# A change to a kernel

A Trainium2 kernel in raw Bass. Each change is traced through the code before it is run; then its result is given, and at the end why.

## The inputs

From the reference program:

~~~python
kernel_name = 'mk_vit_tower_d1_tok_img512_r4_ed41d7'
~~~

The reference program's inputs, by name, type and shape:

~~~text
x: float32 [64, 2, 104, 104]
L0_tok_gamma: float32 [10, 104, 104]
L0_tok_beta: float32 [10, 104, 104]
L0_tok_W: float32 [128, 10, 8, 8]
L0_tok_b: float32 [128]
L0_attn_Wqkv: float32 [1536, 128]
L0_attn_Wout: float32 [128, 512]
L0_attn_bout: float32 [128]
L0_attn_proj: float32 [64, 64]
L0_ffn_Wg: float32 [128, 8]
L0_ffn_W: float32 [8, 128, 512]
L0_ffn_V: float32 [8, 128, 512]
L0_ffn_W2: float32 [8, 512, 128]
~~~

## The kernel

This version passes the check below. Parts that the changes do not touch are left out, as marked.

~~~python
from contextlib import ExitStack
import numpy as np
import concourse.bass as bass
from concourse import mybir
F32 = mybir.dt.float32
F32R = mybir.dt.float32r
U32 = mybir.dt.uint32
I32 = mybir.dt.int32
ALU = mybir.AluOpType
ACT = mybir.ActivationFunctionType
AX_X = mybir.AxisListType.X
B, C, S = 64, 2, 104
PATCH, HALF = 8, 4
NP1 = S // PATCH
NP2 = NP1 + 1
TOK = NP1 * NP1
D = 128
HEADS, DH, NF = 8, 64, 64
F, E = 512, 8
NTOK = B * TOK
GI = 8
NG = B // GI
R0, R1 = GI * NP1, GI * NP2
NPAIR = B // 2
PT = 2 * TOK
NCH, HEAD = 3, 128
TAIL = TOK - HEAD
COLS, ROWS = divmod(HEAD, NP1)
PLACES = [run for i in range(2) for run in (
    (i, 0, i, 0, COLS, 0, NP1), (i, COLS * NP1, i, COLS, 1, 0, ROWS),
    (2, 64 * i, i, COLS, 1, ROWS, NP1 - ROWS), (2, 64 * i + NP1 - ROWS, i, COLS + 1, NP1 - COLS - 1, 0, NP1))]
QW = 2 * HEAD + 64 + TAIL + 1
NTRASH = 4 * 128
# ... lines 34 to 36 left out
NSTAT = 5 * C * S * S
TT = 256
CAP = NTOK + TT
TILES_E = -(-NTOK // TT)
# ... lines 41 to 48 stand in the diff
    SEG[_k] = (_o, _o + _n)
# ... lines 50 to 55 stand in the diff
        return c[:, SEG[k][0]:SEG[k][1]]
    p = np.arange(128)
    seg("ident")[:] = np.eye(128)
    same = (p[:R1, None] // NP2 == np.arange(R1)[None] // NP2) / NSTAT
    seg("sel44")[:R1] = same
    seg("sel0")[:R1, :R0] = (p[:R1, None] // NP2 == np.arange(R0)[None] // NP1) / NSTAT
    edge = ((p % NP2 == 0) | (p % NP2 == NP2 - 1)).astype(np.float32)
    seg("wab")[:, 0] = 5 - 2 * edge
    seg("wab")[:, 1] = edge - 2
    for h in range(HEADS):
        for r in (0, 32, 64, 96):
            seg("selr")[r + h, h * NF:(h + 1) * NF] = 1
        seg("e127")[D - 1, h * HEADS + h] = 1
    seg("iota8")[:] = np.arange(8)
# ... lines 70 to 85 left out
def at_least(eng, sem, value):
    if not (isinstance(value, int) and value <= 0):
        eng.wait_ge(sem, value)
def wait_alone(eng, met, *waits):
    waits = [(q, v if isinstance(v, int) else eng.to_reg(v)) for q, v in waits]
    eng.wait_ge(*met)
    for q, v in waits:
        at_least(eng, q, v)
def build(nc, x, gamma, beta, convw, convb, wqkv, wout, bout, proj, wg, ffw, ffv, ffw2, const, out):
    with ExitStack() as ctx:
        cst = ctx.enter_context(nc.sbuf_tensor("cst", [128, NKEPT], F32))
        counts = ctx.enter_context(nc.sbuf_tensor("counts", [128, E], F32))
        table = ctx.enter_context(nc.sbuf_tensor("table", [1, NT, 3], I32))
        wv_all = ctx.enter_context(nc.sbuf_tensor("wv_all", [128, E, 2, F], F32))
        sorted_rows = nc.dram_tensor("sorted_rows", [E * CAP + TT + NTRASH, RW], F32, kind="Internal").ap()
        bank = [ctx.enter_context(nc.psum_tensor(f"bank{i}", [128, 512], F32)) for i in range(8)]
        tokens(nc, x, gamma, beta, convw, convb, wqkv, wout, bout, proj, wg, ffw, ffv, ffw2, const, out, cst, counts, table,
               wv_all, sorted_rows, bank)
def tokens(nc, x, gamma, beta, convw, convb, wqkv, wout, bout, proj, wg, ffw, ffv, ffw2, const, out, cst, counts, table,
               wv_all, sorted_rows, bank):
    with ExitStack() as ctx:
        def sb(name, shape, dt=F32):
            return ctx.enter_context(nc.sbuf_tensor(name, shape, dt))
        def sem(name):
            return ctx.enter_context(nc.semaphore(name))
        def K(k):
            return cst[:, SEG[k][0]:SEG[k][1]]
        ident, ones, tri = K("ident"), K("ones"), K("tri")
# ... lines 114 to 120 left out
        wct = sb("wct", [128, 5, D])
        wqp = sb("wqp", [128, 2, HEADS * NF], F32R)
        wkp = sb("wkp", [128, 2, HEADS * NF], F32R)
        pick_head = sb("pick_head", [104, 4, 128], F32R)
        wvo = sb("wvo", [128, HEADS, D + HEADS])
        wg_sb = sb("wg_sb", [128, E])
        bout_sb = sb("bout_sb", [128, 1])
        convb_sb = sb("convb_sb", [128, 1])
# ... lines 129 to 141 left out
        braw = attn[0:5 * NP1, 0:C * PATCH * S].rearrange("p (c k x) -> p c k x", c=C, k=PATCH)
# ... lines 143 to 147 left out
        ident_gate = sb("ident_gate", [128, D + E])
# ... lines 149 to 163 left out
        before = sb("before", [128, NCH + 1, E], F32R)
        whole_numbers = sb("whole_numbers", [128, 2, 128], F32R)
# ... lines 166 to 176 left out
        with ExitStack() as images:
            def sb_image(name, shape):
                return images.enter_context(nc.sbuf_tensor(name, shape, F32))
# ... lines 180 to 194 left out
        graw = big[0:5 * NP1, 0:C * PATCH * S].rearrange("p (c k x) -> p c k x", c=C, k=PATCH)
        patched = [wv_all[0:5 * NP1].rearrange("p e m f -> p (e m f)")[:, C * PATCH * S * t:C * PATCH * S * (t + 1)]
# ... lines 197 to 199 left out
        def s(name):
            if name not in S_:
                S_[name] = sem(name)
            return S_[name]
        o = 5 * C * PATCH * S
        wc_raw = big[:, o:o + 640].rearrange("p (g k) -> p g k", g=5)
        wo_raw = big[:, o + 640:o + 1152].rearrange("p (j e) -> p j e", j=4)
        pj_raw = big[0:NF, o + 1152:o + 1280].rearrange("p (t d) -> p t d", t=2)
        pjT = big[:, o + 1280:o + 1408]
        woT = big[:, o + 1408:o + 2432].rearrange("p (j h n) -> p j h n", j=4, h=2)
        bT = big[:, o + 2432:o + 3277].rearrange("p (g x y) -> p g x y", g=5, y=NP1)
        selr = big[:, o + 3789:o + 4301]
        wv_c = big[:, o + 3277:o + 3789].rearrange("p (j d) -> p j d", j=4)
        qkv_raw = xrow_all[:, 0:12 * D].rearrange("p (t j d) -> p t j d", t=3, j=4)
# ... lines 214 to 227 left out
        def steps(eng, step):
# ... lines 229 to 246 left out
        setup_met = (s("const_in"), 16)
        def load_rows(eng, g):
            for b in range(GI):
                img = x[bass.ds(GI * g + b, 1)].rearrange("b c y x -> (b c) y x")
                eng.dma_start(raw0[NP1 * b:NP1 * (b + 1)], img.rearrange("c (y k) x -> y c k x", k=PATCH)
                              ).then_inc(s("raw0_in"), 16)
        def load_inner(eng, g, images_):
            for b in images_:
# ... lines 255 to 260 stand in the diff
                eng.dma_start(raw44[p0:R1:NP2, :, k0:k0 + HALF], imgs[:, :, y0:y0 + HALF]).then_inc(s("raw_in"), 16)
        pad = K("padrow").rearrange("p (a n) -> p a n", a=2)
        def pad_ends(eng, of_experts):
            for e in of_experts:
                r = eng.value_load(ends[0:1, e:e + 1], min_val=e * CAP, max_val=e * CAP + NTOK)
                eng.dma_start(sorted_rows[bass.ds(r, TT)].rearrange("(a p) n -> p a n", a=2), pad).then_inc(s("pads_out"), 16)
        @block.sync
# ... lines 268 to 295 stand in the diff
                    sp.wait_ge(s("gamma_mm"), 2)
                    sp.wait_ge(s("beta_mm"), 2)
                    for e in range(E):
                        sp.dma_start(wv_all[:, e, 0], ffw[e]).then_inc(s("weights_in"), 16)
# ... lines 300 to 304 left out
                if c:
                    m = n - 2
                    sp.wait_ge(s("h2_copied"), m + 1)
                    image = out[bass.ds(m * PT, PT)].rearrange("(i y x) d -> i x y d", i=2, y=NP1)
# ... lines 309 to 319 left out
            sp.wait_ge(s("pads_out"), 16 * (1 + E))
# ... lines 321 to 324 left out
        def _(pe):
            def image_stats(G):
                pe.wait_ge(s("part_ready"), G + 1)
                at_least(pe, s("front_evac"), NPIECE * G)
                pe.matmul(image_sum[:, 0:2], K("sel44")[0:R1], part[:, 0:2], start=True, stop=True)
                pe.matmul(image_sum[:, 2:4], K("sel0")[0:R1], part[:, 0:2], start=True, stop=True
                          ).then_inc(s("imgstat_done"), 1)
            def front_piece(G, f, at_bank=0, ahead=0):
                pe.wait_ge(s("norm_done"), 3 * G + 2 + max(1 - kind for kind, _, _ in PIECES[f]))
                pe.wait_ge(s("pads_normal"), 2 * (G + 1))
                at_least(pe, s("front_evac"), NPIECE * G + f - ahead)
                if f == 0:
                    pe.wait_ge(s("imgstat_read"), G + 1)
                at = 0
                for kind, px0, w in PIECES[f]:
                    src, rows = ((nrm0, R0), (nrm44, R1))[kind]
                    for px in range(px0, px0 + w):
                        t = pe.transpose(bank[at_bank][:, at:at + rows], src[:, px], ident[0:rows, 0:rows])
                        at += rows
                t.then_inc(s("front_t"), 1)
            def turn_maps(o_, t, half):
                for px in range(*HALVES[half]):
                    at = 5 * NP1 * (px - HALVES[half][0])
# ... lines 348 to 403 stand in the diff
                def front(i):
                    if fr and k in TURN and TURN[k][i] is not None:
                        front_piece(g + 1, TURN[k][i])
                def broadcast(j):
                    pe.matmul(bank[(7, 1)[j % 2]][:, 0:PT + 2], pick_head[:, j], rparts[0:104].rearrange("p i t -> p (i t)"),
                              start=True, stop=True).then_inc(s("bc_done"), 1)
                def k_tokens(j):
                    products(bank[4 + j % 2][:, :], lambda a_: xT[:, pb, a_, 128 * j:128 * j + 128], lambda a_: wkp[:, a_]
                             ).then_inc(s("k_mm"), 1)
                def q_feature(j):
                    products(bank[4 + j % 2][:, 0:QW], lambda a_: wqp[:, a_, 128 * j:128 * j + 128],
                             lambda a_: xT[:, pb, a_, 0:QW]).then_inc(s("q_mm"), 1)
                def rank():
# ... lines 417 to 420 left out
                        pe.wait_ge(s("h2_copied"), n - 2)
                        pe.wait_ge(s("logit_read"), n - 2)
                    pe.matmul(ranks[:, :], whole_numbers[:, 0], before[:].rearrange("p c e -> p (c e)"), start=True, stop=False)
                    pe.matmul(ranks[:, 0:NCH * E], whole_numbers[:, 1], both[:].rearrange("p c e -> p (c e)"), start=False, stop=True
# ... lines 425 to 430 stand in the diff
                    pe.wait_ge(s("rank_squares"), 2)
                    pe.wait_ge(s("gate_centred"), 1)
                if b:
                    pe.wait_ge(s("xT_low"), mb + 1)
# ... lines 435 to 437 left out
                if c:
# ... lines 439 to 441 left out
                    for j in range(4):
                        for hf, first in enumerate(FIRST):
# ... lines 444 to 464 left out
                if a:
                    pe.wait_ge(s("h1_ready"), n + 1)
                    at_least(pe, s("h2_copied"), n - 2)
                    at_least(pe, s("logit_read"), n - 2)
# ... lines 469 to 474 stand in the diff
                front(0)
                if c:
                    broadcast(1)
                for j in range(NCH):
# ... lines 479 to 490 left out
                    pe.wait_ge(s("x_ones"), mb + 1)
                    pe.wait_ge(s("k_exp"), NCH * mb + 1)
                    at_least(pe, s("m_evac"), 4 * mb)
                    context_head(pb, 0)
# ... lines 495 to 500 stand in the diff
                        pe.wait_ge(s("qn_done"), 4 * mc + 4)
                        for j in range(4):
                            t = pe.matmul(bank[7][:, TOK * i:TOK * i + TOK], mm[:, pc, i, j, 0:D],
# ... lines 504 to 541 left out
            def transpose_tokens(src, done):
                for ch in range(NCH):
                    t = pe.transpose(bank[3][:, 128 * ch:128 * ch + 128], src(ch), ident)
                t.then_inc(done, 1)
# ... lines 546 to 561 left out
            steps(pe, step)
            expert_tensor(pe)
        @block.vector
        def _(ve):
            ve.memset(raw44[:, 0], 0.0).then_inc(s("pads_zero"), 1)
            ve.memset(pjT, 0.0).then_inc(s("setup_zero"), 1)
            ve.memset(woT, 0.0).then_inc(s("setup_zero"), 1)
            ve.memset(h1T[:, :, 2 * HEAD:], 0.0)
            ve.memset(zeros, 0.0).then_inc(s("setup_zero"), 1)
            ve.memset(mm[:, :, :, :, D + HEADS:], 0.0).then_inc(s("sums_zero"), 1)
            ve.wait_ge(s("setup_zero"), 3)
            for p in range(2):
                for a_ in range(2):
# ... lines 575 to 583 stand in the diff
            ve.tensor_reduce(colsum[:, 1:2], edges[:].rearrange("p r e x -> p (r e x)"), AX_X, ALU.add).then_inc(s("colsum_ready"), 1)
            def image_parts(G):
                ve.wait_ge(s("colsum_ready"), 4 * (G + 1))
                sums = colsum[:].rearrange("p (s e) -> p e s", e=2)
                ve.tensor_scalar(part[:, 2:4], sums[:, 0], K("wab")[0:R1, 0:1], None, ALU.mult).then_inc(s("part_a"), 1)
                ve.wait_ge(s("part_a"), G + 1)
                at_least(ve, s("imgstat_done"), G)
                ve.scalar_tensor_tensor(out=part[:, 0:2], in0=sums[:, 1], scalar=K("wab")[0:R1, 1:2], in1=part[:, 2:4],
                                        op0=ALU.mult, op1=ALU.add).then_inc(s("part_ready"), 1)
            def image_var(G):
                ve.wait_ge(s("imgstat_done"), G + 1)
                ve.tensor_copy(imgstat[:], image_sum[:, :].rearrange("p (l s) -> p l s", l=2)).then_inc(s("imgstat_read"), 1)
                ve.wait_ge(s("imgstat_read"), G + 1)
                ve.tensor_tensor(imgtmp[:], imgstat[:, :, 0], imgstat[:, :, 0], ALU.mult).then_inc(s("mean_squared"), 1)
                ve.wait_ge(s("mean_squared"), G + 1)
                ve.tensor_tensor(imgvar[:], imgstat[:, :, 1], imgtmp[:], ALU.subtract).then_inc(s("imgvar_ready"), 1)
            def image_shift(G):
                ve.wait_ge(s("imgrstd_ready"), G + 1)
                ve.scalar_tensor_tensor(out=imgshift[:], in0=imgstat[:, :, 0], scalar=-1.0, in1=imgrstd[:],
                                        op0=ALU.mult, op1=ALU.mult).then_inc(s("imgshift_ready"), 1)
                ve.wait_ge(s("imgshift_ready"), G + 1)
                for at, lo in ((0, 0), (NP2 - 1, HALF)):
                    ve.tensor_copy(nrm44[:, at].rearrange("p (k i) -> p k i", i=PATCH)[:, :, lo:lo + HALF],
# ... lines 607 to 630 stand in the diff
                for kind, px0, w in PIECES[f]:
                    n_ = (NP1, NP2)[kind]
                    src = bank[at_bank][:, at:at + GI * n_ * w].rearrange("p (x b y) -> p x b y", x=w, b=GI)
                    at += GI * n_ * w
                    for q, dy, dx in ([(0, 0, 0)] if kind == 0 else [(1, 1, 0), (2, 1, 1), (3, 0, 0), (4, 0, 1)]):
                        lo, hi = max(px0 - dx, 0), min(px0 + w - dx, NP1)
                        if lo >= hi:
                            continue
                        i0 = lo + dx - px0
                        dst = patches[:, par, q].rearrange("p b (x y) -> p x b y", y=NP1)
                        t = ve.tensor_tensor(dst[:, lo:hi], src[:, i0:i0 + hi - lo, :, dy:dy + NP1],
                                             gam[:, q, lo:hi].unsqueeze(2).to_broadcast([128, hi - lo, GI, NP1]), ALU.mult)
                t.then_inc(s("front_evac"), 1)
            def norm_stats(src, which, m, stat, agg):
                for ch in range(NCH):
                    ve.bn_stats(bns[:, which, ch], src(ch)).then_inc(stat, 1)
                wait_alone(ve, setup_met, (stat, NCH * m + NCH))
                for ch in range(NCH):
                    ve.bn_aggr(mv[:, which, ch], bns[:, which, ch]).then_inc(agg, 1)
# ... lines 650 to 677 stand in the diff
                half = lambda off: 2 * g + (k + off) // 2
                def front(i):
                    if fr and k in TURN and TURN[k][i] is not None:
                        if TURN[k][i] == 0:
                            at_least(ve, s("conv_done"), 4 * g)
                        front_piece(g + 1, TURN[k][i], 1 - par)
                def normalise(j):
                    ve.wait_ge(s("bc_done"), 4 * mc + j + 1)
                    q = qf[:, pc, j].rearrange("p (i t) -> p i t", i=2)
                    ve.tensor_tensor(q, q, bank[(7, 1)[j % 2]][:, 0:PT + 2].rearrange("p (i t) -> p i t", i=2)[:, :, 0:TOK],
                                     ALU.mult).then_inc(s("qn_done"), 1)
                def scaled_gaps():
                    ve.wait_ge(s("ln2_rstd"), md + 1)
                    ve.tensor_tensor(gaps[:], gap[:], rstd[:, 1], ALU.mult).then_inc(s("gap_ready"), 1)
# ... lines 692 to 699 left out
                if c:
                    ve.wait_ge(s("d8_done"), mc + 1)
                    ve.tensor_scalar(dsum[:], bank[7][:, 0:PART], 1e-6, None, ALU.add).then_inc(s("dsum_ready"), 1)
# ... lines 703 to 727 left out
                if a:
                    ve.wait_ge(s("conv_done"), n + 1)
                    at_least(ve, s("h2t_done"), n - 3)
                    for part, tok in ((heads, slice(0, HEAD)), (tails, slice(HEAD, TOK))):
                        t = ve.tensor_tensor(part(h1T[:, k]), by_image(bank[1][:, 0:PT])[:, :, tok],
                                             cbeta[:, tok].unsqueeze(1).to_broadcast([128, 2, tok.stop - tok.start]), ALU.add)
# ... lines 734 to 736 left out
                if fr and k == 1:
                    image_shift(g + 1)
                if c:
                    normalise(0)
# ... lines 741 to 746 stand in the diff
                if c:
                    normalise(2)
                if a:
                    ve.wait_ge(s("ln1_rstd"), n + 1)
                    at_least(ve, s("g_done"), 2 * (n - 1))
                    for ch in range(NCH):
                        t = ve.tensor_scalar(xtok[:, pc, ch], bank[2][:, D * ch:D * ch + D], mv[:, 0, ch, 0:1],
                                             rstd[:, 0, ch:ch + 1], ALU.subtract, ALU.mult)
# ... lines 755 to 759 left out
                front(1)
                if a:
                    ve.wait_ge(s("xt_done"), n + 1)
                    ve.memset(xtok[:, pc, :, D - 1:D], 1.0).then_inc(s("x_ones"), 1)
# ... lines 764 to 769 stand in the diff
                    ve.wait_ge(s("out_done"), mc + 1)
                    for part, tok in ((heads, slice(0, HEAD)), (tails, slice(HEAD, TOK))):
                        t = ve.scalar_tensor_tensor(out=part(h1T[:, (k + 2) % 4]), in0=by_image(bank[7][:, 0:PT])[:, :, tok],
                                                    scalar=bout_sb[:, 0:1], in1=part(h1T[:, (k + 2) % 4]), op0=ALU.add, op1=ALU.add)
                    t.then_inc(s("attn_added"), 1)
                if fr and k == 0:
                    image_parts(g + 1)
                front(2)
# ... lines 778 to 786 left out
            def best(m):
# ... lines 788 to 792 left out
                ve.tensor_tensor(gap[:], top[:, :, 1], top[:, :, 0], ALU.subtract).then_inc(s("gap_whole"), 1)
                ve.wait_ge(s("gap_whole"), m + 1)
            def choose(m):
# ... lines 796 to 799 left out
                ve.tensor_tensor(topf[:], topi[:, :, 0:2], K("dup").rearrange("p (c j) -> p c j", c=NCH), ALU.add
                                 ).then_inc(s("topf_ready"), 1)
                ve.wait_ge(s("topf_ready"), m + 1)
                for j in range(2):
                    t = ve.tensor_tensor(pick[:, j], K("iota8").unsqueeze(1).to_broadcast([128, NCH, E]),
                                         topf[:, :, j:j + 1].to_broadcast([128, NCH, E]), ALU.is_equal)
                t.then_inc(s("pick_ready"), 1)
                ve.wait_ge(s("pick_ready"), m + 1)
                ve.tensor_tensor(both[:], pick[:, 0], pick[:, 1], ALU.add).then_inc(s("both_ready"), 1)
# ... lines 809 to 815 left out
            def place(m, p, scattered):
                ve.wait_ge(s("egap_ready"), m + 1)
                at_least(ve, s(f"scattered{p}"), scattered)
                ve.tensor_scalar(esum[:], egap[:], 1.0, None, ALU.add).then_inc(s("esum_ready"), 1)
# ... lines 820 to 822 left out
                ve.tensor_tensor(xrow[:, p, 1, :, D], egap[:], xrow[:, p, 0, :, D], ALU.mult).then_inc(s("w1_ready"), 1)
                ve.wait_ge(s("rank_done"), m + 1)
                rank = ranks[:, :].rearrange("p (c e) -> p c e", c=NCH + 1)
                ve.tensor_tensor(slots[:], rank[:, 0:NCH], K("iotacap").unsqueeze(1).to_broadcast([128, NCH, E]), ALU.add
                                 ).then_inc(s("slots_ready"), 1)
# ... lines 828 to 830 left out
                ve.tensor_tensor(pslot[:], slots[:].unsqueeze(1).to_broadcast([128, 2, NCH, E]), pick[:], ALU.mult).then_inc(s("pslot_ready"), 1)
                ve.wait_ge(s("pslot_ready"), m + 1)
                ve.tensor_reduce(slotf[:], pslot[:], AX_X, ALU.add).then_inc(s("slotf_ready"), 1)
                ve.wait_ge(s("slotf_ready"), m + 1)
                ve.tensor_tensor(sloti[:, p], slotf[:], K("junk").rearrange("p (q j c) -> p q j c", q=2, j=2)[:, p], ALU.add
                                 ).then_inc(s("sloti_ready"), 1)
# ... lines 837 to 843 left out
            chain(ve.tensor_tensor(endf[:], counts[0:1], K("iotacap")[0:1], ALU.add))
# ... lines 845 to 859 left out
            ve.tensor_scalar(table[:, :, 0], row[:], float(E * CAP), None, ALU.min).then_inc(s("table_ready"), 1)
# ... lines 861 to 864 left out
            ve.tensor_copy(table[:, 0:1, 2], K("lag")[0:1, 0:1])
            ve.tensor_tensor(table[:, 1:, 2], K("lag")[0:1, 1:], inner[:, 1:], ALU.subtract).then_inc(s("table_ready"), 1)
            expert_vector(ve)
        @block.scalar
        def _(ac):
            def copy_edges(G):
                ac.wait_ge(s("raw_in"), 16 * NRAW * (G + 1))
                rows = raw44[:].rearrange("p c k x -> p (c k) x")
                for e_, lo in ((0, 0), (1, S - HALF)):
                    ac.activation(edges[:, :, e_], rows[:, :, lo:lo + HALF], ACT.Copy).then_inc(s("edges_ready"), 1)
            def image_sums(G):
                at_least(ac, s("front_t"), NPIECE * G)
                at_least(ac, s("norm_done"), 3 * G)
                at_least(ac, s("part_ready"), G)
                copy_edges(G)
                ac.activation(nrm44[:, 0:NP1].rearrange("p x n -> p (x n)"), raw44[:].rearrange("p c k x -> p (c k x)"), ACT.Copy,
                              accum_out=colsum[:, 0:1]).then_inc(s("colsum_ready"), 1)
                ac.wait_ge(s("edges_ready"), 2 * (G + 1))
                ac.activation(edge_out[:], edges[:], ACT.Copy, accum_out=colsum[:, 1:2]).then_inc(s("colsum_ready"), 1)
# ... lines 884 to 890 left out
            def image_norm(G, kind):
# ... lines 892 to 902 left out
                else:
                    to = nrm44[:].rearrange("p x (k i) -> p k x i", i=PATCH)
                    src = raw44[:].rearrange("p c k (x h i) -> p (c k) x h i", h=2, i=HALF)
                    scaled(to[:, :, 0:NP1, HALF:], src[:, :, :, 0])
                    scaled(to[:, :, 1:NP2, 0:HALF], src[:, :, :, 1])
# ... lines 908 to 914 left out
            ac.wait_ge(s("beta_in"), 16 * 5)
            ac.copy(patched[1].rearrange("p x (k i) -> p k x i", i=PATCH),
                    braw.rearrange("p c k (x i) -> p (c k) x i", i=PATCH)).then_inc(s("beta_patched"), 1)
            for half, (lo, hi) in enumerate(HALVES):
                ac.wait_ge(s("beta_mm"), half + 1)
# ... lines 920 to 931 stand in the diff
                def m_copy(f):
                    i, jj = f // 2, f % 2
                    ac.wait_ge(s("m_done"), 4 * mb + f + 1)
                    ac.copy(mm[:, pb, i, 2 * jj:2 * jj + 2, 0:D + HEADS],
                            bank[(6, 1)[jj]][:, 0:2 * (D + HEADS)].rearrange("p (j n) -> p j n", j=2)).then_inc(s("m_evac"), 1)
# ... lines 937 to 952 left out
                        ac.activation(kf[:, ch], bank[4 + ch % 2][:, :], ACT.Exp).then_inc(s("k_exp"), 1)
                if fr and k == 1:
                    image_norm(g + 1, 1)
                if d:
# ... lines 957 to 968 stand in the diff
                    image_norm(g + 1, 0)
                if b:
                    at_least(ac, s("m_done"), 4 * mb)
                    ac.wait_ge(s("g_done"), 2 * mb + 1)
                    ac.copy(gT[:, 0], bank[6][:, :]).then_inc(s("g_copied"), 1)
                    ac.wait_ge(s("g_done"), 2 * mb + 2)
                    ac.copy(gT[:, 1], bank[1][:, :]).then_inc(s("g_copied"), 1)
                    at_least(ac, s("out_done"), mb - 1)
                    m_copy(0)
                if c:
# ... lines 979 to 981 left out
                    ac.copy(h2[:, pc], h2_rows[:, :, 0:D]).then_inc(s("h2_copied"), 1)
# ... lines 983 to 985 left out
            steps(ac, step)
# ... lines 987 to 992 left out
        def _(po):
            def root(dst, src, tmp, eps, half, v_done, r_done, turn):
                po.tensor_scalar(tmp, src, eps, 1.0, ALU.add, ALU.mult).then_inc(v_done, 1)
                po.wait_ge(v_done, turn + 1)
                po.tensor_tensor(dst, tmp, half, ALU.pow).then_inc(r_done, 1)
            def image_root(G):
# ... lines 999 to 1011 stand in the diff
                if a:
                    wait_alone(po, setup_met, (s("ln1_mv"), NCH * (n + 1)), (s("ln1_x"), n))
                    root(rstd[:, 0], mv[:, 0, :, 1], vare[:, 0], 1e-5, K("mhalf")[:, 0:NCH], s("ln1_vare"), s("ln1_rstd"), n)
                def scatter(chunks, p=pd):
                    for ch in chunks:
                        for j in range(2):
                            po.indirect_dma_start(sorted_rows, bass.IndirectOffsetOnAxis(sloti[:, p, j, ch:ch + 1], 0),
                                                  xrow[:, p, j, ch], None).then_inc(s(f"scattered{p}"), 16)
                if a and n > 3:
                    wait_alone(po, setup_met, (s("sloti_ready"), md), (s("w1_ready"), md))
# ... lines 1022 to 1024 left out
                if d:
                    wait_alone(po, setup_met, (s("ln2_x"), md + 1), (s("tok_next"), md))
                    po.tensor_copy(xrow[:, pd, 1, :, 0:D], xrow[:, pd, 0, :, 0:D]).then_inc(s("row_ready"), 1)
                    for j in range(2):
                        po.tensor_copy(xrow[:, pd, j, :, D + 1], tokid[:]).then_inc(s("row_ready"), 1)
                    wait_alone(po, setup_met, (s("row_ready"), 3 * (md + 1)))
                    po.tensor_scalar(tokid[:], tokid[:], float(PT), 1.0, ALU.add, ALU.mult).then_inc(s("tok_next"), 1)
                if d and not late:
                    wait_alone(po, setup_met, (s("sloti_ready"), md + 1), (s("w1_ready"), md + 1))
                    scatter(range(before_root))
                if c:
                    wait_alone(po, setup_met, (s("ln2_mv"), NCH * (mc + 1)), (s("ln2_x"), mc))
                    root(rstd[:, 1], mv[:, 1, :, 1], vare[:, 1], 1e-5, K("mhalf")[:, 0:NCH], s("ln2_vare"), s("ln2_rstd"), mc)
                if d and not late:
                    wait_alone(po, setup_met, (s("sloti_ready"), md + 1))
# ... lines 1040 to 1044 left out
def experts(nc, ctx, s, met, ffw2, out, K, ident, table, wv_all, sorted_rows, bank):
    def sb(name, shape, dt=F32):
        return ctx.enter_context(nc.sbuf_tensor(name, shape, dt))
# ... lines 1048 to 1056 left out
    def steps(step):
# ... lines 1058 to 1131 left out
    def scalar(ac):
# ... lines 1133 to 1137 left out
        def copy_x(t, h, p):
            ac.wait_ge(s("tok_t"), t + 1)
            at_least(ac, s("hv_done"), 4 * (t - 1))
            ac.copy(xT[:, p, 0], bank[6 + p][:, 0:TT]).then_inc(s("xT_high_e"), 1)
        def step(t, h, p, w, more, prev, more2):
            for fc in range(4):
# ... lines 1144 to 1149 left out
                ac.activation(sil[:, fc % 2], bank[fc][:, 0:TT], ACT.Silu).then_inc(s("silu_done"), 1)
# ... lines 1151 to 1157 left out
    def vector(ve):
        def low_w(t, w):
# ... lines 1160 to 1162 left out
            ve.tensor_tensor(wv[:, w, 1].rearrange("p m n -> p (m n)"),
                             wv_all[:, bass.ds(e, 1)].rearrange("p e m n -> p (e m n)"),
                             wv[:, w, 0].rearrange("p m n -> p (m n)").bitcast(F32), ALU.subtract).then_inc(s("w_low"), 1)
# ... lines 1166 to 1173 left out
        def product(t, p, fc):
# ... lines 1175 to 1177 left out
            ve.tensor_tensor(hid[:, p, fc], sil[:, fc % 2], bank[fc][:, TT:2 * TT], ALU.mult).then_inc(s("h_done"), 1)
        def scale(t, h, p):
# ... lines 1180 to 1206 left out
    def gpsimd(po):
        def add(t, h, p):
            if not (isinstance(t, int) and t == 0):
                others = po.value_load(table[0:1, bass.ds(t, 1), 2], min_val=16, max_val=16 + 32 * NT)
                wait_alone(po, met, (s("y_scaled"), t + 1), (s(f"added{p}"), 32 * h + 16), (s(f"added{1 - p}"), others))
            else:
                wait_alone(po, met, (s("y_scaled"), t + 1), (s(f"added{p}"), 32 * h + 16))
            for a in range(2):
                po.indirect_dma_start(out, bass.IndirectOffsetOnAxis(dest[:, p, a:a + 1], 0), yo[:, p, a], None,
                                      compute_op=ALU.add).then_inc(s(f"added{p}"), 16)
        pad = K("padrow").rearrange("p (a n) -> p a n", a=2)
        for p in range(2):
            po.dma_start(out[NTOK + 128 * p:NTOK + 128 * p + 128], pad[:, p, 0:D]).then_inc(s(f"added{p}"), 16)
        po.wait_ge(s("table_ready"), 3)
# ... lines 1221 to 1225 left out
        for p in range(2):
            po.wait_ge(s(f"added{p}"), 16 * NT + 16)
# ... lines 1228 to 1248 left out
~~~

## The check

Each version is built for the chip and then run in the instruction-level simulator with its race detector on. The run must end, and the outputs must be finite and agree with the reference within bounds. A version can fail by a data race, a semaphore race, a deadlock, NaN or inf, wrong values, a read of memory that it has not written, or a refusal by the build. The simulator fills memory that was never written with NaN and refuses most reads of bytes that still belong to an earlier tile.

## Change 1, to the kernel above

~~~diff
--- before.py
+++ after.py
@@ -41,8 +41,8 @@
 NT = (2 * NTOK) // TT + E
 RW = D + 2
 QS = DH ** -0.5
-_SEGS = dict(ident=128, sel44=R1, sel0=R1, wab=2, e127=HEADS * HEADS, iota8=8, iotacap=8,
-             dup=2 * NCH, junk=4 * NCH, tri=128, ones=128, tok=NCH, mhalf=4, padrow=2 * RW, tile=NT, lag=NT, steps=TILES_E, incl=E * E,
+_SEGS = dict(ident=128, sel44=R1, sel0=R1, wab=2, mhalf=4, e127=HEADS * HEADS, iota8=8, iotacap=8,
+             dup=2 * NCH, junk=4 * NCH, tri=128, ones=128, tok=NCH, padrow=2 * RW, tile=NT, lag=NT, steps=TILES_E, incl=E * E,
              selr=(HEADS // 2) * 128)
 SEG, _o = {}, 0
 for _k, _n in _SEGS.items():
@@ -50,6 +50,7 @@
     _o += _n
 NCONST = _o
 NKEPT = SEG["selr"][0]
+NEARLY = SEG["e127"][0]
 def constants():
     c = np.zeros((128, NCONST), np.float32)
     def seg(k):
@@ -255,6 +256,10 @@
                 img = x[bass.ds(GI * g + b, 1)].rearrange("b c y x -> (b c) y x")
                 eng.dma_start(raw44[NP2 * b + 1:NP2 * b + NP1], img[:, HALF:S - HALF].rearrange("c (y k) x -> y c k x", k=PATCH)
                               ).then_inc(s("raw_in"), 16)
+        def load_map(eng, raw, src, done):
+            for q in range(5):
+                eng.dma_start(raw[NP1 * q:NP1 * (q + 1)], src[C * q:C * q + C].rearrange("c (y k) x -> y c k x", k=PATCH)
+                              ).then_inc(done, 16)
         def load_edges(eng, g):
             imgs = x[bass.ds(GI * g, GI)]
             for p0, k0, y0 in ((0, HALF, 0), (NP1, 0, S - HALF)):
@@ -268,28 +273,33 @@
         def _(sp):
             sp.wait_ge(s("pads_zero"), 2)
             load_inner(sp, 0, range(GI // 2, GI))
-            sp.dma_start(cst[:], const[:, 0:NKEPT]).then_inc(s("const_in"), 16)
-            sp.dma_start(wc_raw, convw.rearrange("e (g c) y x -> e g (c y x)", g=5)).then_inc(s("wc_in"), 16)
+            sp.dma_start(cst[:, 0:NEARLY], const[:, 0:NEARLY]).then_inc(s("const_in"), 16)
+            load_map(sp, graw, gamma, s("gamma_in"))
             for t in range(2):
                 sp.dma_start(pj_raw[:, t], proj).then_inc(s("pj_in"), 16)
+            load_rows(sp, 0)
+            sp.dma_start(wc_raw, convw.rearrange("e (g c) y x -> e g (c y x)", g=5)).then_inc(s("wc_in"), 16)
+            load_map(sp, braw, beta, s("beta_in"))
+            sp.dma_start(convb_sb[:], convb.rearrange("(d a) -> d a", a=1)).then_inc(s("convb_in"), 16)
+            sp.dma_start(qkv_raw, wqkv.rearrange("(t j e) d -> e t j d", t=3, e=128)).then_inc(s("qkv_in"), 16)
             sp.dma_start(wo_raw, wout.rearrange("o (j e) -> o j e", j=4)).then_inc(s("wo_in"), 16)
-            load_rows(sp, 0)
-            sp.dma_start(qkv_raw, wqkv.rearrange("(t j e) d -> e t j d", t=3, e=128)).then_inc(s("qkv_in"), 16)
-            sp.dma_start(wg_sb[:], wg).then_inc(s("wg_in"), 16)
-            sp.dma_start(convb_sb[:], convb.rearrange("(d a) -> d a", a=1)).then_inc(s("bias_in"), 16)
-            sp.dma_start(bout_sb[:], bout.rearrange("(d a) -> d a", a=1)).then_inc(s("bias_in"), 16)
+            sp.dma_start(cst[:, NEARLY:], const[:, NEARLY:NKEPT]).then_inc(s("kept_in"), 16)
             sp.dma_start(selr, const[:, NKEPT:]).then_inc(s("sel_in"), 16)
             sp.dma_start(tokid[:], const[:, SEG["tok"][0]:SEG["tok"][1]]).then_inc(s("tok_in"), 16)
+            sp.dma_start(wg_sb[:], wg).then_inc(s("wg_in"), 16)
+            sp.dma_start(bout_sb[:], bout.rearrange("(d a) -> d a", a=1)).then_inc(s("bout_in"), 16)
             def load_group(g):
                 at_least(sp, s("norm_done"), 3 * g)
                 load_rows(sp, g)
                 load_inner(sp, g, range(GI))
                 load_edges(sp, g)
-            sp.wait_ge(s("const_in"), 16)
-            sp.dma_start(sorted_rows[E * CAP:E * CAP + TT].rearrange("(a p) n -> p a n", a=2), pad).then_inc(s("pads_out"), 16)
             def step(n, k, g, par, a, b, c, d, fr):
                 if n == 0:
                     load_group(1)
+                if n == 1:
+                    sp.wait_ge(s("kept_in"), 16)
+                    sp.dma_start(sorted_rows[E * CAP:E * CAP + TT].rearrange("(a p) n -> p a n", a=2), pad
+                                 ).then_inc(s("pads_out"), 16)
                 if k == 2 and g + 2 < NG:
                     load_group(g + 2)
                 if n == 2:
@@ -348,56 +358,58 @@
                     q = pe.transpose(o_[:, at:at + 5 * NP1], patched[t][:, px], ident[0:5 * NP1, 0:5 * NP1])
                 return q
             pe.wait_ge(s("const_in"), 16)
+            image_stats(0)
+            pe.wait_ge(s("pj_in"), 32)
+            pe.transpose(bank[4][:, 0:64], pj_raw.rearrange("p t d -> p (t d)"), ident[0:NF, 0:NF]).then_inc(s("pj_mm"), 1)
             pe.wait_ge(s("gamma_patched"), 1)
             for half in range(2):
                 turn_maps(bank[5 + half], 0, half).then_inc(s("gamma_mm"), 1)
-            image_stats(0)
+            def front(f):
+                front_piece(0, f, (0, 7)[f % 2], 1)
+            front(0)
             pe.wait_ge(s("wc_in"), 16)
             for g in range(4):
                 mm_ = pe.transpose(bank[1][:, 128 * g:128 * g + 128], wc_raw[:, g], ident)
             mm_.then_inc(s("wc_mm"), 1)
             pe.transpose(bank[2][:, 0:128], wc_raw[:, 4], ident).then_inc(s("wc_mm"), 1)
-            pe.wait_ge(s("pj_in"), 32)
-            pe.transpose(bank[4][:, 0:64], pj_raw.rearrange("p t d -> p (t d)"), ident[0:NF, 0:NF]).then_inc(s("pj_mm"), 1)
-            pe.wait_ge(s("wo_in"), 16)
-            for j in range(4):
-                mm_ = pe.transpose(bank[3][:, 128 * j:128 * j + 128], wo_raw[:, j], ident)
-            mm_.then_inc(s("wo_mm"), 1)
-            def front(f):
-                front_piece(0, f, (0, 7)[f % 2], 1)
-            front(0)
             front(1)
-            pe.wait_ge(s("qkv_in"), 16)
-            pe.wait_ge(s("pj_copied"), 2)
+            front(2)
             pe.wait_ge(s("gam_copied"), 2)
-            for t in range(2):
-                for j in range(4):
-                    mm_ = pe.matmul(bank[4 + t][:, 128 * j:128 * j + 128], qkv_raw[:, t, j], pjT, start=True, stop=True)
-                mm_.then_inc(s("qk_mm"), 1)
-            front(2)
             pe.wait_ge(s("beta_patched"), 1)
             turn_maps(bank[6], 1, 0).then_inc(s("beta_mm"), 1)
-            pe.wait_ge(s("wo_copied"), 2)
-            pe.wait_ge(s("wc_copied"), 2)
-            pe.wait_ge(s("wv_centred"), 1)
-            for jj in range(2):
-                for j in range(2 * jj, 2 * jj + 2):
-                    mm_ = pe.matmul(bank[(3, 1)[jj]][:, 256 * (j % 2):256 * (j % 2) + 256], wv_c[:, j],
-                                    woT[:, j].rearrange("p h n -> p (h n)"), start=True, stop=True)
-                mm_.then_inc(s("vo_mm"), 1)
-            pe.wait_ge(s("wg_in"), 16)
-            pe.matmul(bank[2][:, 256:256 + E], ones, wg_sb[:], start=True, stop=True).then_inc(s("gate_mean"), 1)
             front(3)
             pe.wait_ge(s("beta_copied"), 1)
             turn_maps(bank[6], 1, 1).then_inc(s("beta_mm"), 1)
             front(4)
-            front(5)
+            pe.wait_ge(s("wc_copied"), 2)
             pe.wait_ge(s("beta_copied"), 2)
             for g in range(5):
                 mm_ = pe.matmul(bank[2][:, 0:TOK], wct[:, g], bT[:, g].rearrange("p x y -> p (x y)"), start=(g == 0), stop=(g == 4))
             mm_.then_inc(s("cbeta_mm"), 1)
+            front(5)
             front(6)
-            pe.wait_ge(s("vo_copied"), 2)
+            def query_key_weights():
+                pe.wait_ge(s("qkv_in"), 16)
+                pe.wait_ge(s("pj_copied"), 2)
+                for t in range(2):
+                    for j in range(4):
+                        mm_ = pe.matmul(bank[4 + t][:, 128 * j:128 * j + 128], qkv_raw[:, t, j], pjT, start=True, stop=True)
+                    mm_.then_inc(s("qk_mm"), 1)
+                pe.wait_ge(s("wo_in"), 16)
+                for j in range(4):
+                    mm_ = pe.transpose(bank[6][:, 128 * j:128 * j + 128], wo_raw[:, j], ident)
+                mm_.then_inc(s("wo_mm"), 1)
+            def output_weights():
+                pe.wait_ge(s("wo_copied"), 2)
+                pe.wait_ge(s("wv_centred"), 1)
+                for jj in range(2):
+                    for j in range(2 * jj, 2 * jj + 2):
+                        mm_ = pe.matmul(bank[6 + jj][:, 256 * (j % 2):256 * (j % 2) + 256], wv_c[:, j],
+                                        woT[:, j].rearrange("p h n -> p (h n)"), start=True, stop=True)
+                    mm_.then_inc(s("vo_mm"), 1)
+                pe.wait_ge(s("wg_in"), 16)
+                pe.wait_ge(s("kept_in"), 16)
+                pe.matmul(bank[2][:, 384:384 + E], ones, wg_sb[:], start=True, stop=True).then_inc(s("gate_mean"), 1)
             def step(n, k, g, par, a, b, c, d, fr):
                 mb, mc, md = n - 1, n - 2, n - 3
                 pb, pc, pd = (k + 1) % 2, k % 2, (k + 1) % 2
@@ -425,6 +437,7 @@
                               ).then_inc(s("rank_done"), 1)
                 if n == 1:
                     pe.wait_ge(s("qk_low"), 2)
+                    pe.wait_ge(s("vo_copied"), 2)
                 if n == 2:
                     pe.wait_ge(s("pick_copied"), 1)
                     pe.wait_ge(s("sums_zero"), 1)
@@ -469,6 +482,8 @@
                     for ch in range(NCH):
                         t = pe.transpose(bank[2][:, D * ch:D * ch + D], chunk(h1T[:, k], ch), ident)
                     t.then_inc(s("h1t_done"), 1)
+                if n == 0:
+                    query_key_weights()
                 if b:
                     pe.wait_ge(s("q_exp"), 4 * mb + 2)
                     q_feature(3)
@@ -495,6 +510,8 @@
                 if a:
                     pe.wait_ge(s("ln1_x"), n + 1)
                     transpose_tokens(lambda ch: xtok[:, pc, ch], s("xt_done"))
+                if n == 0:
+                    output_weights()
                 front(1)
                 for i in range(2):
                     if c:
@@ -575,9 +592,6 @@
                     ve.tensor_copy(xT[:, p, a_], zeros)
             ve.tensor_copy(before[:].rearrange("p c e -> p (c e)"), zeros[:, 0:(NCH + 1) * E])
             ve.tensor_copy(rparts[:].rearrange("p i t -> p (i t)"), zeros[:, 0:PT + 2])
-            ve.wait_ge(s("gamma_in"), 16 * 5)
-            ve.tensor_copy(patched[0].rearrange("p x (k i) -> p k x i", i=PATCH),
-                           graw.rearrange("p c k (x i) -> p (c k) x i", i=PATCH)).then_inc(s("gamma_patched"), 1)
             ve.wait_ge(s("raw_in"), 16 * NRAW)
             ve.tensor_reduce(colsum[:, 0:1], raw44[:].rearrange("p c k x -> p (c k x)"), AX_X, ALU.add).then_inc(s("colsum_ready"), 1)
             ve.wait_ge(s("edges_ready"), 2)
@@ -607,24 +621,19 @@
                                    imgshift[:, 0:1].unsqueeze(2).to_broadcast([R1, C * PATCH, HALF])).then_inc(s("pads_normal"), 1)
             ve.wait_ge(s("const_in"), 16)
             image_parts(0)
+            image_var(0)
+            ve.wait_ge(s("gamma_in"), 16 * 5)
+            ve.tensor_copy(patched[0].rearrange("p x (k i) -> p k x i", i=PATCH),
+                           graw.rearrange("p c k (x i) -> p (c k) x i", i=PATCH)).then_inc(s("gamma_patched"), 1)
+            image_shift(0)
+            ve.wait_ge(s("pj_mm"), 1)
+            for h in range(2):
+                ve.tensor_copy(pjT[64 * h:64 * h + 64, 64 * h:64 * h + 64], bank[4][64 * h:64 * h + 64, 0:64]).then_inc(s("pj_copied"), 1)
             for half, (lo, hi) in enumerate(HALVES):
                 ve.wait_ge(s("gamma_mm"), half + 1)
                 ve.tensor_copy(gam[:, :, lo:hi].rearrange("p g x y -> p x g y"),
                                bank[5 + half][:, 0:5 * NP1 * (hi - lo)].rearrange("p (x g y) -> p x g y", x=hi - lo, g=5)
                                ).then_inc(s("gam_copied"), 1)
-            image_var(0)
-            ve.wait_ge(s("wc_mm"), 1)
-            ve.tensor_copy(wct[:, 0:4].rearrange("p g k -> p (g k)"), bank[1][:, :]).then_inc(s("wc_copied"), 1)
-            image_shift(0)
-            ve.wait_ge(s("wc_mm"), 2)
-            ve.tensor_copy(wct[:, 4], bank[2][:, 0:128]).then_inc(s("wc_copied"), 1)
-            ve.wait_ge(s("pj_mm"), 1)
-            for h in range(2):
-                ve.tensor_copy(pjT[64 * h:64 * h + 64, 64 * h:64 * h + 64], bank[4][64 * h:64 * h + 64, 0:64]).then_inc(s("pj_copied"), 1)
-            ve.wait_ge(s("wo_mm"), 1)
-            for h in range(2):
-                ve.tensor_copy(woT[64 * h:64 * h + 64, :, h], bank[3][64 * h:64 * h + 64, :].rearrange("p (j n) -> p j n", j=4)
-                               ).then_inc(s("wo_copied"), 1)
             def front_piece(G, f, par, at_bank=0):
                 ve.wait_ge(s("front_t"), NPIECE * G + f + 1)
                 at = 0
@@ -650,28 +659,40 @@
             for f in range(NPIECE):
                 front_piece(0, f, 0, (0, 7)[f % 2])
                 if f == 0:
-                    ve.wait_ge(s("qkv_in"), 16)
-                    for j in range(4):
-                        t = ve.tensor_scalar(wv_c[:, j], qkv_raw[:, 2, j], qkv_raw[:, 2, j, D - 1:D], None, ALU.subtract)
-                    t.then_inc(s("wv_centred"), 1)
-            for t, scale in ((0, QS), (1, 1.0)):
-                ve.wait_ge(s("qk_high"), t + 1)
-                hi, lo = ((wqp, wkp)[t][:, a_] for a_ in range(2))
-                ve.scalar_tensor_tensor(out=lo, in0=bank[4 + t][:, :], scalar=scale, in1=hi.bitcast(F32),
-                                        op0=ALU.mult, op1=ALU.subtract).then_inc(s("qk_low"), 1)
+                    ve.wait_ge(s("wc_mm"), 1)
+                    ve.tensor_copy(wct[:, 0:4].rearrange("p g k -> p (g k)"), bank[1][:, :]).then_inc(s("wc_copied"), 1)
+                    ve.wait_ge(s("wc_mm"), 2)
+                    ve.tensor_copy(wct[:, 4], bank[2][:, 0:128]).then_inc(s("wc_copied"), 1)
             ve.wait_ge(s("cbeta_mm"), 1)
-            ve.wait_ge(s("bias_in"), 32)
+            ve.wait_ge(s("convb_in"), 16)
             ve.tensor_scalar(cbeta[:], bank[2][:, 0:TOK], convb_sb[:, 0:1], None, ALU.add).then_inc(s("cbeta_ready"), 1)
-            ve.tensor_copy(ident_gate[:, 0:D], ident)
-            for which, square in enumerate((ones, tri)):
-                ve.tensor_copy(whole_numbers[:, which], square).then_inc(s("rank_squares"), 1)
-            ve.wait_ge(s("gate_mean"), 1)
-            ve.scalar_tensor_tensor(out=ident_gate[:, D:], in0=bank[2][:, 256:256 + E], scalar=-1.0 / D, in1=wg_sb[:],
-                                    op0=ALU.mult, op1=ALU.add).then_inc(s("gate_centred"), 1)
-            ve.wait_ge(s("sel_in"), 16)
-            ve.tensor_copy(pick_head[:], selr[0:104].rearrange("p (j f) -> p j f", j=4)).then_inc(s("pick_copied"), 1)
-            ve.tensor_copy(wvo[:, :, D:], K("e127").rearrange("p (h g) -> p h g", h=HEADS)).then_inc(s("wvo_ready"), 1)
             ve.wait_ge(s("cbeta_ready"), 1)
+            def output_weights():
+                ve.wait_ge(s("qkv_in"), 16)
+                for j in range(4):
+                    t = ve.tensor_scalar(wv_c[:, j], qkv_raw[:, 2, j], qkv_raw[:, 2, j, D - 1:D], None, ALU.subtract)
+                t.then_inc(s("wv_centred"), 1)
+                ve.wait_ge(s("wo_mm"), 1)
+                for h in range(2):
+                    ve.tensor_copy(woT[64 * h:64 * h + 64, :, h], bank[6][64 * h:64 * h + 64, :].rearrange("p (j n) -> p j n", j=4)
+                                   ).then_inc(s("wo_copied"), 1)
+            def late_weights():
+                for t, scale in ((0, QS), (1, 1.0)):
+                    ve.wait_ge(s("qk_high"), t + 1)
+                    hi, lo = ((wqp, wkp)[t][:, a_] for a_ in range(2))
+                    ve.scalar_tensor_tensor(out=lo, in0=bank[4 + t][:, :], scalar=scale, in1=hi.bitcast(F32),
+                                            op0=ALU.mult, op1=ALU.subtract).then_inc(s("qk_low"), 1)
+                ve.tensor_copy(ident_gate[:, 0:D], ident)
+                ve.wait_ge(s("kept_in"), 16)
+                for which, square in enumerate((ones, tri)):
+                    ve.tensor_copy(whole_numbers[:, which], square).then_inc(s("rank_squares"), 1)
+                ve.tensor_copy(wvo[:, :, D:], K("e127").rearrange("p (h g) -> p h g", h=HEADS)).then_inc(s("wvo_ready"), 1)
+                ve.wait_ge(s("sel_in"), 16)
+                ve.tensor_copy(pick_head[:], selr[0:104].rearrange("p (j f) -> p j f", j=4)).then_inc(s("pick_copied"), 1)
+                ve.wait_ge(s("gate_mean"), 1)
+                ve.scalar_tensor_tensor(out=ident_gate[:, D:], in0=bank[2][:, 384:384 + E], scalar=-1.0 / D, in1=wg_sb[:],
+                                        op0=ALU.mult, op1=ALU.add).then_inc(s("gate_centred"), 1)
+                ve.wait_ge(s("bout_in"), 16)
             def step(n, k, g, par, a, b, c, d, fr):
                 mb, mc, md = n - 1, n - 2, n - 3
                 pb, pc, pd = (k + 1) % 2, k % 2, (k + 1) % 2
@@ -741,6 +762,8 @@
                 if a:
                     ve.wait_ge(s("h1t_done"), n + 1)
                     norm_stats(lambda ch: bank[2][:, D * ch:D * ch + D], 0, n, s("ln1_bn"), s("ln1_mv"))
+                if n == 0:
+                    output_weights()
                 if c:
                     normalise(1)
                 front(0)
@@ -764,6 +787,8 @@
                     ve.wait_ge(s("xT_high"), n + 1)
                     ve.tensor_tensor(xT[:, pc, 1], bank[3][:, 0:NCH * 128], xT[:, pc, 0].bitcast(F32), ALU.subtract
                                      ).then_inc(s("xT_low"), 1)
+                if n == 0:
+                    late_weights()
                 if d:
                     place(md, pd, 96 * half(-3))
                 if c:
@@ -920,12 +945,15 @@
                 ac.copy(bT[:, :, lo:hi].rearrange("p g x y -> p x g y"),
                         bank[6][:, 0:5 * NP1 * (hi - lo)].rearrange("p (x g y) -> p x g y", x=hi - lo, g=5)
                         ).then_inc(s("beta_copied"), 1)
-                ac.wait_ge(s("qk_mm"), half + 1)
-                ac.mul((wqp, wkp)[half][:, 0], bank[4 + half][:, :], (QS, 1.0)[half]).then_inc(s("qk_high"), 1)
-            for jj in range(2):
-                ac.wait_ge(s("vo_mm"), jj + 1)
-                ac.copy(wvo[:, 4 * jj:4 * jj + 4, 0:D], bank[(3, 1)[jj]][:, :].rearrange("p (h n) -> p h n", h=4)
-                        ).then_inc(s("vo_copied"), 1)
+            def query_key_weights():
+                for t in range(2):
+                    ac.wait_ge(s("qk_mm"), t + 1)
+                    ac.mul((wqp, wkp)[t][:, 0], bank[4 + t][:, :], (QS, 1.0)[t]).then_inc(s("qk_high"), 1)
+            def output_weights():
+                for jj in range(2):
+                    ac.wait_ge(s("vo_mm"), jj + 1)
+                    ac.copy(wvo[:, 4 * jj:4 * jj + 4, 0:D], bank[6 + jj][:, :].rearrange("p (h n) -> p h n", h=4)
+                            ).then_inc(s("vo_copied"), 1)
             def step(n, k, g, par, a, b, c, d, fr):
                 mb, mc, md = n - 1, n - 2, n - 3
                 pb, pc, pd = (k + 1) % 2, k % 2, (k + 1) % 2
@@ -957,12 +985,17 @@
                     ac.wait_ge(s("gap_ready"), md + 1)
                     at_least(ac, s("w1_ready"), md)
                     ac.activation(egap[:], gaps[:], ACT.Exp).then_inc(s("egap_ready"), 1)
-                if fr and k == 0:
+                if n == 0:
+                    query_key_weights()
+                if fr and k == 0 and n > 0:
                     image_sums(g + 1)
                 if a:
                     ac.wait_ge(s("xt_done"), n + 1)
                     at_least(ac, s("k_mm"), NCH * (n - 1))
                     ac.copy(xT[:, pc, 0], bank[3][:, 0:NCH * 128]).then_inc(s("xT_high"), 1)
+                if n == 0:
+                    output_weights()
+                    image_sums(g + 1)
                 if fr and k == 0:
                     image_squares(g + 1)
                 if fr and k == 1:
@@ -999,13 +1032,10 @@
                 wait_alone(po, setup_met, (s("imgvar_ready"), G + 1), (s("norm_done"), 3 * G))
                 root(imgrstd[:], imgvar[:], imgeps[:], 1e-7, K("mhalf")[0:R1, 0:2], s("imgeps_ready"), s("imgrstd_ready"), G)
             po.memset(raw44[:, 1], 0.0).then_inc(s("pads_zero"), 1)
-            for raw, src, done in ((graw, gamma, s("gamma_in")), (braw, beta, s("beta_in"))):
-                for q in range(5):
-                    po.dma_start(raw[NP1 * q:NP1 * (q + 1)], src[C * q:C * q + C].rearrange("c (y k) x -> y c k x", k=PATCH)
-                                 ).then_inc(done, 16)
             po.wait_ge(s("const_in"), 16)
             image_root(0)
             po.wait_ge(s("tok_in"), 16)
+            po.wait_ge(s("kept_in"), 16)
             def step(n, k, g, par, a, b, c, d, fr):
                 mb, mc, md = n - 1, n - 2, n - 3
                 pb, pc, pd = (k + 1) % 2, k % 2, (k + 1) % 2
~~~

### Trace

1. The hunks, in order.
   - `_SEGS`: `mhalf` moves ahead of `e127`.
   - `NEARLY = SEG["e127"][0]` is new.
   - `load_map` is new: five DMAs into `graw` or `braw`, each adding 16.
   - sync: `cst` is split into two DMAs (`const_in`, `kept_in`). The maps move here from gpsimd. Loads are reordered, `bias_in` becomes `convb_in` and `bout_in`, and the `sorted_rows` pad write moves to n == 1.
   - tensor prologue: `image_stats(0)`, the `pj` transpose (bank 4) and the gamma maps (banks 5, 6) come first. Then `front(0)`, `wc` (banks 1, 2), more fronts, beta (bank 6) and cbeta (bank 2). The q/k and output weights become functions on banks 4, 5, 6, 7 and bank 2 columns 384:392.
   - tensor step: n == 1 also waits `vo_copied` 2. The two functions are called at n == 0.
   - vector prologue: the `patched[0]` copy moves after `image_var(0)`. `image_shift(0)` and the `pj` copies move ahead of the `gam` copies. The `wc` copies go after front piece 0, and other work goes into two functions.
   - vector step: calls at n == 0.
   - scalar: two functions, and `image_sums(1)` comes after `output_weights()` at n == 0.
   - gpsimd: the map DMAs are removed and a `kept_in` wait is added.

2. Constants. The early columns are `ident` 128, `sel44` 112, `sel0` 112, `wab` 2 and `mhalf` 4, so `NEARLY` = 358. Does a printed early reader need more? `image_stats` reads `sel44` and `sel0`, `image_parts` reads `wab`, `image_root` reads `K("mhalf")`, and the transposes read `ident`. All lie below 358, behind `const_in` 16. Late names: `ones` on tensor follows `pe.wait_ge(s("kept_in"), 16)`; `tri`, `ones` and `e127` on vector follow the same wait in `late_weights`; the `pad` DMA follows it on sync. `iota8`, `dup` and `iotacap` are read on vector in later steps, after that wait. Closed for the printed readers.

3. Map loads. `gamma_in` reaches 5 × 16 = 80, as does `beta_in`, and the readers wait 16 * 5. `raw0_in` gets its eight DMAs from `load_rows(sp, 0)`, only in another place. `convb_in` and `bout_in` each have one DMA and one wait of 16. These waits take the full count, which the Trainium skill's DMA page requires.

4. Can the prologue block? Tensor: `image_stats(0)` needs `part_ready` 1, from vector's `image_parts(0)`, which needs `colsum_ready` 4. Vector then runs `image_var(0)`, the gamma copy and `image_shift(0)`, which waits `imgrstd_ready` from gpsimd. Gpsimd needs `const_in` and `imgvar_ready`, both available. Vector next waits `pj_mm`, issued right after `image_stats(0)`, then `gamma_mm` 1 and 2, which need `gamma_patched` 1, already given. No cycle.

5. Vector then waits `front_t` 1, and after piece 0 waits `wc_mm` 1 and 2. Tensor issues `front(0)`, the `wc` transposes, then `front(1)` on bank 7 (threshold 1 − 1 = 0) and `front(2)` on bank 0, which needs `front_evac` 1. Vector gives that in piece 0. Then `gam_copied` 2 is long met. No cycle here.

6. The moved `gam` copies. Who writes and who reads `gam`? The vector engine does both. The writes are `ve.tensor_copy(gam[:, :, lo:hi]...)` with `.then_inc(s("gam_copied"), 1)`, for two halves. The first read is in `front_piece(0, 0, 0, 0)`: `gam[:, q, lo:hi].unsqueeze(2).to_broadcast(...)`. Is the read ordered after completion of the writes? After the change the loop over `HALVES` is the last vector work before `for f in range(NPIECE): front_piece(...)`; between them stand only function definitions. The only wait between is `ve.wait_ge(s("front_t"), NPIECE * G + f + 1)`, that is `front_t` >= 1.

7. What does `front_t` = 1 imply? Tensor's `front(0)` waits `norm_done`, `pads_normal` >= 2, `imgstat_read` >= 1, and `front_evac` with threshold 0 − 1, which is skipped. `pads_normal` is raised in `image_shift(0)`, which now runs before the `gam` copies. `norm_done` comes from scalar, whose map work concerns beta and not `gam`. Tensor's own `pe.wait_ge(s("gam_copied"), 2)` stands after `front(2)`, so it cannot have passed when `front_t` becomes 1. `gamma_mm` precedes the copies.

8. The order before the change, for comparison. The copies came first and `image_shift(0)` after them on the same queue. `pads_normal` 2 was therefore raised by a later vector instruction, tensor waited for it in `front(0)`, and `front_t` 1 carried that back to vector. The chain copy, `pads_normal`, `front_t`, multiply was complete. Moving `image_shift(0)` ahead of the copies cuts it, and no new wait on `gam_copied` is placed on vector.

9. Could queue order or the pipeline flush close it? The Trainium skill's vector engine page says the DRAIN does not make a same-engine read-after-write safe and reports stale reads between two consecutive instructions without a semaphore. The kernel waits in its other such places, for example `ve.wait_ge(s("part_a"), G + 1)` and `ve.wait_ge(s("cbeta_ready"), 1)`. Could half 0 be covered by half 1's wait? `gamma_mm` 2 comes from tensor, which has not waited for `gam_copied` 1, so neither half is covered. Whichever half piece 0 reads, its bytes were written by one of these two copies. The read is unordered on every schedule, even when `front_t` arrives late in time.

10. Later pieces: piece 1 waits `front_t` 2, whose tensor side still precedes the `gam_copied` wait. Only from piece 3 on does tensor's wait stand behind it.

11. Remaining places: banks. `wo` into bank 6 at n == 0 follows `beta_copied` 1 (tensor) and tensor's wait `beta_copied` 2. The `vo` products in banks 6 and 7 follow `wo_copied` 2, raised by vector after all seven front evacuations and after its read of bank 6. The gate mean in bank 2 columns 384:392 follows `ln1_x` 1, so vector's bank 2 reads are over. Those close.

12. Remaining places: step 0 ordering. Scalar waits `qk_mm`, then `xt_done`, then `vo_mm`, then runs `image_sums(1)`. Tensor gives `qk_mm` after the h1 transposes, `xt_done` after `ln1_x`, and `vo_mm` after `wv_centred` and `wo_copied`, which vector raises after `norm_stats`. Vector's `late_weights()` needs `qk_high` and `gate_mean`, both reachable, and `image_parts(1)` follows it. No cycle in the printed lines.

13. Weighing. Counts, constants and the new step 0 hand-offs close as printed. The one open fault is certain: vector reads `gam` in the first front piece with nothing ordering it after its own two copies, since `pads_normal` no longer follows them. It arises in the prologue, before any output. The forecast is a data race on `gam` in SBUF, reported by the race detector.

Verdict before the run: it fails with a data race (chance of passing: 6 in 100).

### Result

The version failed with a data race.

~~~text
RaceCondition: Single-core race (core 0)
READ(gam) without proper synchronization with prior op WRITE(gam) which is DVE instruction #26, but this READ is only synchronized with DVE instructions through #23.
Prior Instruction I-5781 : DVE TensorCopy wait:S[gamma_mm]>=1 out=[dt.float32@gam_set:[[845, 128], [13, 7], [169, 5], [1, 13]]] in=[dt.float32@bank5_set:[[512, 128], [1, 455]]]  update:S[gam_copied]++1
Current Instruction I-5785 : DVE TensorTensor wait:S[front_t]>=1 out=[dt.float32@patches_set+1352:[[13520, 128], [13, 4], [169, 8], [1, 13]]] in=[dt.float32@bank0_set+1:[[512, 128], [14, 32], [1, 13]], dt.float32@gam_set+169:[[845, 128], [13, 4], [0, 8], [1, 13]]] op=AluOpType.mult 
~~~

## Trying a fix

Steps 6 to 9 found this fault. I-5781 (DVE #26) is the first `gam` copy; I-5785, held only by `front_t` >= 1, is synchronized with DVE through #23. A repair must make vector await both copies before its first front piece.

~~~diff
--- before.py
+++ after.py
@@ -657,4 +657,5 @@
                 for ch in range(NCH):
                     ve.bn_aggr(mv[:, which, ch], bns[:, which, ch]).then_inc(agg, 1)
+            ve.wait_ge(s("gam_copied"), 2)
             for f in range(NPIECE):
                 front_piece(0, f, 0, (0, 7)[f % 2])
~~~

Each of the two copies adds 1 to `gam_copied`, so a wait for 2 just before the loop orders every `gam` read after both. The copies need only `gamma_mm`, which tensor gives before its first front piece, so no cycle arises. Tensor's own wait for 2 is unaffected. The remaining risk is a second fault that the first hid, most likely in the step 0 work or in buffers aliased in left-out lines. Chance of passing: 82 in 100.

The patched version passed the check.

The passing run bears out that the reads of `gam` by the front pieces are now ordered after both copies, and the check found no second fault behind the race; the patched version was not run on a chip. One sentence before the run asked too much: a repair need not make vector await both copies before its first front piece. The message shows that piece 0 reads columns 0 to 3 of `gam`, and the first copy writes columns 0 to 6, so a wait for 1 would do there. The second copy has to be awaited only before the first piece that reads its columns. The wait cures the fault and keeps the whole of change 1. The printed lines show no other place to mend.

## Why change 1 failed

The deciding rule is in the message and the code: a vector read needs a wait or an explicit drain after an earlier vector write of the same bytes. Before the change, `imgstat_read` and `pads_normal`, both awaited by tensor in `front(0)`, were raised after the copies and covered them. Harm on a chip is not run and unclear: the page named in step 9 measured stale reads between consecutive operations and says one intervening one removes them, and here the second-half copy lies between.

The trace in hindsight. The forecast was right, by the right cause. Steps 6 to 8 decided it and hold: the moved copies, what `front_t` 1 proves, and the cut chain through `pads_normal`. Pieces 0 and 1 were uncovered. Step 10 is true of tensor's own wait, but it leaves out that piece 2 was already covered another way: `front(2)` waits `front_evac` 1, which vector raises at the end of piece 0, after both copies. Step 9 left open which half is read; the message settles it as the first. The doubts closed in steps 4, 5, 11 and 12 agree with the passing run of the patched version, which shares those lines. Step 11 leaned on the unprinted place of the `ln1_x` increment.

To carry over. When code is reordered, check for each moved write which later semaphore used to carry its completion to the reader. An increment that now precedes the write proves nothing about it, even on the same vector queue.
